# A change to a kernel

A Trainium2 kernel in Tile. Each change is traced through the code before it is run; then its result is given, and at the end why.

## The inputs

From the reference program:

~~~python
kernel_name = 'mk_adj_preln_d4_adj_512_44c83b'
~~~

The reference program's inputs, by name, type and shape:

~~~text
x: float32 [3327, 512]
adj: int32 [3327, 3327]
L0_gnn_W: float32 [512, 512]
L0_gnn_a_src: float32 [8, 64]
L0_gnn_a_dst: float32 [8, 64]
L1_gnn_W: float32 [512, 512]
L1_gnn_a_l: float32 [4, 128]
L1_gnn_a_r: float32 [4, 128]
L2_gnn_W: float32 [512, 512]
L2_gnn_attn: float32 [1024, 1]
L3_gnn_W: float32 [8, 512, 64]
L3_gnn_a: float32 [8, 128]
~~~

## The kernel

This version passes the check below. Parts that the changes do not touch are left out, as marked.

~~~python
import itertools
from contextlib import ExitStack
import concourse.bass as bass
import concourse.tile as tile
from concourse import mybir
from concourse.ap import dram_disjoint_views
from concourse.masks import make_identity
from concourse._compat import with_exitstack
F32 = mybir.dt.float32
U8 = mybir.dt.uint8
BF16 = mybir.dt.bfloat16
I32 = mybir.dt.int32
AF = mybir.ActivationFunctionType
OP = mybir.AluOpType
AX = mybir.AxisListType
P = 128
SLOPE = 0.2
EPS = 1e-5
TINY = 1e-37
HEADS = [8, 4, 1, 8]
SELF = [True, True, False, False]
ELU = [False, True, True, False]
BANK = 512
KMAX = 40
SEGS = 16
CAPS = [36, 25, 23, 22, 21, 21, 20, 20, 19, 19, 18, 18, 17, 17, 17, 16, 16, 15, 15, 15, 14, 14, 13, 13, 12, 11]
BOOST = 4096.0
FAR = -30000.0
ROW = 528
GROUP = 4
DENSE = [0, 1, 9, 3]
ND = max(DENSE)
ROUND = 1.5 * 2.0 ** 23
@with_exitstack
def tile_gat_dense(ctx: ExitStack, tc: tile.TileContext, x, adjT, ws, avs, out):
    nc = tc.nc
    N, F = adjT.shape[0], x.shape[1]
    NT = (N + P - 1) // P
    KC = F // P
    NL = len(HEADS)
    HF = F // 2
    def rows(t):
        return min(P, N - t * P)
    def width(blks):
        return len(blks) * P
    def split(n):
        cuts = [(NT * i + n - 1) // n for i in range(n + 1)]
        return [list(range(a, b)) for a, b in zip(cuts, cuts[1:])]
    EARLY = 1
    CHUNKS = [split(2), split(2), split(6), split(2)]
    WMAX = max(len(b) for c in CHUNKS for b in c) * P
    const = ctx.enter_context(tc.tile_pool(name="const", bufs=1))
    wpool = ctx.enter_context(tc.tile_pool(name="wpool", bufs=1))
    vpool = ctx.enter_context(tc.tile_pool(name="vpool", bufs=NT + EARLY))
    cpool = ctx.enter_context(tc.tile_pool(name="cpool", bufs=2))
    xpool = ctx.enter_context(tc.tile_pool(name="xpool", bufs=15))
    apool = ctx.enter_context(tc.tile_pool(name="apool", bufs=3))
    mpool = ctx.enter_context(tc.tile_pool(name="mpool", bufs=4))
    epool = ctx.enter_context(tc.tile_pool(name="epool", bufs=3))
    work = ctx.enter_context(tc.tile_pool(name="work", bufs=2))
    small = ctx.enter_context(tc.tile_pool(name="small", bufs=4))
    dram = ctx.enter_context(tc.tile_pool(name="dram", bufs=1, space=bass.MemoryType.DRAM))
    ps_o = ctx.enter_context(tc.tile_pool(name="ps_o", bufs=5, space=bass.MemoryType.PSUM))
    ps_t = ctx.enter_context(tc.tile_pool(name="ps_t", bufs=1, space=bass.MemoryType.PSUM))
    ps_v = ctx.enter_context(tc.tile_pool(name="ps_v", bufs=1, space=bass.MemoryType.PSUM))
    ident = const.tile([P, P], F32, name="ident")
    make_identity(nc, ident)
    minus_half = const.tile([P, 1], F32, name="minus_half")
    nc.gpsimd.memset(minus_half, -0.5)
    ones = const.tile([P, 1], F32, name="ones")
    nc.gpsimd.memset(ones, 1.0)
    loops_d = [dram.tile([rows(t), NT * P], U8, name=f"loops_{t}") for t in range(NT)]
    plain_d = [dram.tile([rows(t), NT * P], U8, name=f"plain_{t}") for t in range(NT)]
    x_d = [[x[t * P:t * P + rows(t), :] for t in range(NT)]]
    for l in range(1, NL):
        x_d.append([dram.tile([rows(t), F], F32, name=f"x_{l}_{t}") for t in range(NT)])
    x_d.append([out[t * P:t * P + rows(t), :] for t in range(NT)])
    def first_mask(t, blks):
        p, c0, wd = rows(t), blks[0] * P, width(blks)
        a = epool.tile([P, WMAX], I32, name="a", tag="e")
        real = min(N - c0, wd)
        nc.sync.dma_start(a[:p, :real], adjT[t * P:t * P + p, c0:c0 + real])
        m = mpool.tile([P, WMAX], U8, name="m")
# ... lines 84 to 86 left out
        if t in blks:
            d0 = t * P - c0
            dg = work.tile([P, P], U8, name="dg")
            nc.vector.tensor_copy(dg[:p, :p], m[:p, d0:d0 + p])
            loop = work.tile([P, P], F32, name="loop")
# ... lines 92 to 102 left out
    def load_mask(l, t, blks):
        p, c0, wd = rows(t), blks[0] * P, width(blks)
        m = mpool.tile([P, WMAX], U8, name="m")
        nc.sync.dma_start(m[:p, :wd], (loops_d if SELF[l] else plain_d)[t][:, c0:c0 + wd])
        return m
    class Layer:
        def __init__(self, l):
            self.l, self.H, self.D = l, HEADS[l], F // HEADS[l]
            H, D = self.H, self.D
            self.DV = D + 1 if H > 1 else D
            self.w = wpool.tile([P, KC, 2, HF + 8], F32, name="w")
# ... lines 114 to 116 left out
            for s in range(2):
                av = work.tile([P, F], F32, name="av", tag="xn")
                nc.scalar.dma_start(av, bass.AP(tensor=avs[l].tensor, offset=avs[l].offset + s * F,
                                                ap=[[0, P], [1, F]]))
                for k in range(KC):
                    prod = work.tile([P, F], F32, name="prod", tag="y")
# ... lines 123 to 127 left out
            self.ab = cpool.tile([P, NT, 2, 8], F32, name="ab")
            nc.gpsimd.memset(self.ab, 0.0)
            self.c = cpool.tile([P, NT, 8], F32, name="c")
            self.hs = cpool.tile([P, NT, KC], F32, name="hs")
            self.aT = dram.tile([NT * H, P], F32, name=f"aT_{l}")
            self.vs = [None] * NT
        def project(self, t, xt):
            l, H, D, p = self.l, self.H, self.D, rows(t)
            st = small.tile([P, nc.vector.BN_STATS_DIM], F32, name="st")
            nc.vector.bn_stats(st[:p], xt[:p])
            mv = small.tile([P, nc.vector.BN_AGGR_DIM], F32, name="mv")
            nc.vector.bn_aggr(mv[:p], st[:p])
            ve = small.tile([P, 1], F32, name="ve")
            nc.gpsimd.tensor_scalar_add(ve[:p], mv[:p, 1:2], EPS)
            rstd = small.tile([P, 1], F32, name="rstd")
            nc.gpsimd.tensor_tensor(rstd[:p], ve[:p], minus_half[:p], OP.pow)
            xn = work.tile([P, F], F32, name="xn")
            nc.vector.tensor_scalar(xn[:p], xt[:p], mv[:p, 0:1], rstd[:p], OP.subtract, OP.mult)
            pt = ps_t.tile([P, KC, P], F32, name="pt")
            for k in range(KC):
                nc.tensor.transpose(pt[:, k, :p], xn[:p, k * P:(k + 1) * P], ident[:p, :p])
            hT = work.tile([P, KC, P], F32, name="hT")
# ... lines 150 to 152 left out
            pv = ps_v.tile([P, 2, BANK], F32, name="pv")
# ... lines 154 to 159 left out
            v = vpool.tile([P, 9 * 65], F32, name="v")
# ... lines 161 to 174 left out
        def targets(self, tiles):
            H = self.H
            n = len(tiles) * H
            flat = work.tile([P, P], F32, name="flat")
            nc.gpsimd.tensor_copy(flat[:, :n].rearrange("p (t h) -> p t h", h=H),
                                  self.ab[:, tiles[0]:tiles[-1] + 1, 0, :H])
            pt = ps_t.tile([P, KC, P], F32, name="pt")
            nc.tensor.transpose(pt[:n, 0, :], flat[:, :n], ident)
            aTs = work.tile([P, P], F32, name="aTs")
            nc.vector.tensor_copy(aTs[:n], pt[:n, 0, :])
            nc.sync.dma_start(self.aT[tiles[0] * H:tiles[0] * H + n, :], aTs[:n])
        def target_row(self, h, blks):
            a = apool.tile([P, WMAX], F32, name="arow")
            src = bass.AP(tensor=self.aT.tensor, offset=self.aT.offset + (blks[0] * self.H + h) * P,
                          ap=[[0, P], [self.H * P, len(blks)], [1, P]])
            nc.sync.dma_start(a[:, :len(blks) * P].rearrange("p (t n) -> p t n", n=P), src)
            return a
        def mean(self):
            hm = small.tile([P, KC], F32, name="hm")
            nc.vector.tensor_reduce(hm, self.hs.rearrange("p t k -> p k t"), AX.X, OP.add)
            nc.vector.tensor_scalar(hm, hm, 1.0 / N, None, OP.mult)
            pv = ps_v.tile([P, 2, BANK], F32, name="pv")
            for s in range(2):
                for k in range(KC):
                    nc.tensor.matmul(pv[:, s, :HF], hm[:, k:k + 1].to_broadcast([P, P]),
                                     self.w[:, k, s, :HF], start=(k == 0), stop=(k == KC - 1))
            mean = cpool.tile([P, F], F32, name="mean", bufs=1)
            nc.vector.tensor_copy(mean.rearrange("p (s n) -> p s n", s=2), pv[:, :, :HF])
            return mean
    def elu(y, r, wd):
        neg = work.tile([P, F], F32, name="neg", bufs=1)
        nc.vector.tensor_scalar_min(neg[:r, :wd], y[:r, :wd], 0.0)
        th = work.tile([P, F], F32, name="th", bufs=1)
        nc.scalar.activation(th[:r, :wd], neg[:r, :wd], AF.Tanh, scale=0.5)
        nc.scalar.activation(neg[:r, :wd], neg[:r, :wd], AF.Exp)
        nc.vector.scalar_tensor_tensor(th[:r, :wd], neg[:r, :wd], 1.0, th[:r, :wd], OP.add, OP.mult)
        nc.vector.scalar_tensor_tensor(y[:r, :wd], y[:r, :wd], 0.0, th[:r, :wd], OP.max, OP.add)
    def attend(L, blks, heads, per_bank, xs, us, mean, first):
# ... lines 213 to 216 left out
        slots = [every[i:i + per_bank] for i in range(0, len(every), per_bank)]
        po = [ps_o.tile([P, BANK], F32, name="po") for _ in slots]
        where = {hb: (o, i * DV) for o, s in zip(po, slots) for i, hb in enumerate(s)}
        acc = None
        if H == 1:
            acc = work.tile([P, 5 * P], F32, name="acc", bufs=1)
            nc.gpsimd.memset(acc[:, :wd], 0.0)
        for t in range(NT):
            p = rows(t)
            m = first_mask(t, blks) if first else load_mask(l, t, blks)
            for h, arow in zip(heads, arows):
                e = epool.tile([P, WMAX], F32, name="e")
# ... lines 229 to 234 left out
                for b in blks:
# ... lines 236 to 241 left out
                    nc.tensor.matmul(dst, e[:p, e0:e0 + P], mov,
                                     start=(t == 0 and o0 == 0), stop=(t == NT - 1),
                                     skip_group_check=True)
        den1 = None
        if acc is not None:
            den1 = ps_v.tile([P, 2, BANK], F32, name="pv")
# ... lines 248 to 250 left out
        for o, slot in zip(po, slots):
# ... lines 252 to 257 left out
            rden = small.tile([P, 8], F32, name="rden")
            if SELF[l]:
                nc.vector.reciprocal(rden[:, :n], den)
            else:
                for i, (h, b) in enumerate(slot):
                    if h == 0:
                        nc.vector.tensor_scalar(us[b][:rows(b)], den[:rows(b), i:i + 1], 0.0, None, OP.is_equal)
                nc.vector.tensor_scalar_max(rden[:, :n], den, TINY)
                nc.vector.reciprocal(rden[:, :n], rden[:, :n])
            for i, (h, b) in enumerate(slot):
                r = rows(b)
                xc = xs[b][:r, h * D:(h + 1) * D]
                num = o[:r, i * DV:i * DV + D]
                if ELU[l]:
                    y = work.tile([P, F], F32, name="y")
# ... lines 273 to 280 left out
    def load_x(l, t):
        xt = xpool.tile([P, F], F32, name="xt")
        nc.sync.dma_start(xt[:rows(t)], x_d[l][t])
        return xt
    L = Layer(0)
    for tiles in CHUNKS[0]:
        for t in tiles:
            L.project(t, load_x(0, t))
        L.targets(tiles)
    for l in range(NL):
        H = L.H
# ... lines 292 to 296 left out
        for ci, blks in enumerate(CHUNKS[l]):
            xs = {b: load_x(l, b) for b in blks}
            us = {b: small.tile([P, 1], F32, name="u", bufs=NT) for b in blks} if not SELF[l] else {}
            for h0 in range(0, H, group):
                attend(L, blks, range(h0, h0 + group), per_bank, xs, us, mean, l == 0 and h0 == 0)
            for b in blks:
                r = rows(b)
                if not SELF[l] and not ELU[l]:
                    nc.vector.scalar_tensor_tensor(xs[b][:r], mean[:r], us[b][:r], xs[b][:r], OP.mult, OP.add)
                nc.scalar.dma_start(x_d[l + 1][b], xs[b][:r])
                if nxt is not None and (b < EARLY or b in CHUNKS[l][-1]):
                    nxt.project(b, xs[b])
            if nxt is not None and (blks[-1] < EARLY or blks is CHUNKS[l][-1]):
                nxt.targets(blks)
            elif nxt is not None:
                late.append(blks)
        for blks in late:
            for b in blks:
                if b >= EARLY:
                    nxt.project(b, load_x(l + 1, b))
            nxt.targets(blks)
        L = nxt
def twice(ap, gap):
    return bass.AP(tensor=ap.tensor, offset=ap.offset,
                   ap=[list(ap.ap[0]), [gap, 2], list(ap.ap[-1])])
class Weights:
    def __init__(self, nc, pool, work, l, ws, avs):
        F = ws[l].shape[0]
        HF, KC = F // 2, F // P
        self.l, self.H, self.D = l, HEADS[l], F // HEADS[l]
        self.nc, self.work, self.HF = nc, work, HF
        self.w = pool.tile([P, KC, 2, HF + 8], F32, name="w")
        self.av = pool.tile([P, 2, F], F32, name="av", bufs=1)
# ... lines 330 to 334 left out
        if self.H < 8:
            nc.vector.memset(self.w[:, :, :, HF + self.H:], 0.0)
        self.left = [(s, k) for s in range(2) for k in range(KC)]
    def fold(self):
        if not self.left:
            return
        nc, HF = self.nc, self.HF
        s, k = self.left.pop(0)
        prod = self.work.tile([P, 2 * HF], F32, name="prod", bufs=1)
        nc.vector.tensor_mul(prod.rearrange("p (s n) -> p s n", s=2), self.w[:, k, :, :HF],
# ... lines 345 to 350 left out
def centred(nc, xt, small, work):
    st = small.tile([P, nc.vector.BN_STATS_DIM], F32, name="st")
    nc.vector.bn_stats(st, xt)
    mv = small.tile([P, nc.vector.BN_AGGR_DIM], F32, name="mv")
    nc.vector.bn_aggr(mv, st)
    xn = work.tile([P, xt.shape[1]], F32, name="xn")
    nc.vector.tensor_scalar(xn, xt, mv[:, 0:1], None, OP.subtract)
    ve = small.tile([P, 1], F32, name="ve")
    nc.vector.tensor_scalar_add(ve, mv[:, 1:2], EPS)
    return xn, ve
def rooted(nc, ve, small, half=None):
    if half is not None:
        rstd = small.tile([P, 1], F32, name="root")
        nc.gpsimd.tensor_tensor(rstd, ve, half, OP.pow)
        return rstd
    rstd = small.tile([P, 1], F32, name="rstd")
    hv = small.tile([P, 1], F32, name="hv")
    nc.vector.tensor_scalar(hv, ve, -0.5, None, OP.mult)
    nc.vector.tensor_scalar(rstd.bitcast(I32), ve.bitcast(I32), -0.5, float(0x5F3759DF), OP.mult, OP.add)
    for i in range(3):
        q = small.tile([P, 1], F32, name="q")
        nc.vector.tensor_scalar(q, rstd, rstd, hv, OP.mult, OP.mult)
        r2 = small.tile([P, 1], F32, name="root" if i == 2 else "rstd")
# ... lines 374 to 376 left out
def turned(nc, xn, ident, ps_t):
    KC = xn.shape[1] // P
    pt = ps_t.tile([P, KC, P], F32, name="pt")
    for k in range(KC):
        nc.tensor.transpose(pt[:, k, :], xn[:, k * P:(k + 1) * P], ident)
    return pt
def cut(nc, pt, work):
    hT = work.tile(list(pt.shape), F32, name="hT")
    nc.scalar.activation(hT, pt, AF.Relu)
    return hT
def projected(nc, W, hT, ps_v):
    KC = hT.shape[1]
    HF = KC * P // 2
    pv = ps_v.tile([P, 2, BANK], F32, name="pv")
    for s in range(2):
        for k in range(KC):
            nc.tensor.matmul(pv[:, s, :HF + 8], hT[:, k, :], W.w[:, k, s, :],
                             start=(k == 0), stop=(k == KC - 1))
    return pv
def scaled(nc, pv, rstd, work):
    v = work.tile([P, ROW], F32, name="v", bufs=3)
    nc.scalar.activation(v.rearrange("p (s n) -> p s n", s=2), pv[:, :, :ROW // 2], AF.Copy, scale=rstd)
    return v
def centred_by_scalar(nc, xt, small, work):
    F = xt.shape[1]
    waste = work.tile([P, F], F32, name="waste", bufs=1)
    nm = small.tile([P, 1], F32, name="nm")
    nc.scalar.activation(waste, xt, AF.Copy, scale=-1.0 / F, accum_out=nm)
    xn = work.tile([P, F], F32, name="xn")
    nc.scalar.activation(xn, xt, AF.Identity, bias=nm)
    squares = small.tile([P, 1], F32, name="squares")
    waste = work.tile([P, F], F32, name="waste", bufs=1)
    nc.scalar.activation(waste, xn, AF.Square, accum_out=squares)
    ve = small.tile([P, 1], F32, name="ve")
    nc.scalar.activation(ve, squares, AF.Copy, scale=1.0 / F, bias=EPS)
    return xn, ve
class Slots:
    class Part:
        def __init__(self, pool, name, blocks):
            self.blocks, c = [], 0
            for t0, t1 in blocks:
                k = CAPS[t0] if t0 >= min(DENSE) else 1
                self.blocks.append((t0, t1, k, c))
                c += (t1 - t0) * k
            self.columns = c
            self.idx = pool.tile([P, c], I32, name="idx" + name)
            self.twice = pool.tile([P, c], I32, name="twice" + name)
    def __init__(self, pool, NT):
        self.parts = [self.Part(pool, "a", [(18, NT)]), self.Part(pool, "b", [(1, 18), (0, 1)])]
    def __call__(self, t, k, twice=False, count=1):
        for p in self.parts:
            for t0, t1, n, c in p.blocks:
                if t0 <= t < t1:
                    at = c + (t - t0) * n + k
                    return (p.twice if twice else p.idx)[:, at:at + count]
@with_exitstack
def tile_gat_stack(ctx: ExitStack, tc: tile.TileContext, x, adj, adjT, ws, avs, out):
    nc = tc.nc
    NP, F = x.shape
    N = adjT.shape[0]
    NT = NP // P
    SEG = NP // SEGS
    BINS = KMAX + 1
    const = ctx.enter_context(tc.tile_pool(name="const", bufs=1))
    dram = ctx.enter_context(tc.tile_pool(name="dram", bufs=1, space=bass.MemoryType.DRAM))
    tabx = dram.tile([NP + 1, 2 * ROW], F32, name="tabx")
    tabs = [dram.tile([NP + 1, ROW], F32, name=f"tab{i}") for i in range(2)]
    ident = const.tile([P, P], F32, name="ident")
    make_identity(nc, ident)
    half = const.tile([P, 1], F32, name="half")
    nc.gpsimd.memset(half, -0.5)
    slots = Slots(const, NT)
    bad = const.tile([1, 1], I32, name="bad")
    late = ctx.enter_context(tc.tile_pool(name="late", bufs=1))
    L = late.tile([P, NT, KMAX], F32, name="L")
    low = late.tile([P, NT, P], F32, name="low")
    spare = late.tile([P, 2, slots.parts[1].columns], F32, name="spare")
    with ExitStack() as c1:
        once = c1.enter_context(tc.tile_pool(name="once", bufs=1))
        wpool = c1.enter_context(tc.tile_pool(name="w0", bufs=1))
        apool = c1.enter_context(tc.tile_pool(name="adj", bufs=3))
        kpool = c1.enter_context(tc.tile_pool(name="key", bufs=3))
        work = c1.enter_context(tc.tile_pool(name="work0", bufs=2))
        small = c1.enter_context(tc.tile_pool(name="small0", bufs=4))
        ps_t = c1.enter_context(tc.tile_pool(name="ps_t0", bufs=1, space=bass.MemoryType.PSUM))
        ps_v = c1.enter_context(tc.tile_pool(name="ps_v0", bufs=1, space=bass.MemoryType.PSUM))
        ps_n = c1.enter_context(tc.tile_pool(name="ps_n", bufs=2, space=bass.MemoryType.PSUM))
        ps_k = c1.enter_context(tc.tile_pool(name="ps_k", bufs=1, space=bass.MemoryType.PSUM))
        ps_i = c1.enter_context(tc.tile_pool(name="ps_i", bufs=1, space=bass.MemoryType.PSUM))
        keys = once.tile([P, NP], I32, name="keys")
        nc.gpsimd.iota(keys, [[-1, NP]], base=NP, channel_multiplier=0)
        fixed = ps_k.tile([P, BANK], F32, name="fixed")
        ahead, boost, bins, one = fixed[:, :P], fixed[:, P:2 * P], fixed[:, 2 * P:2 * P + BINS], fixed[:, 298:299]
        nc.scalar.activation(boost, ident, AF.Copy, scale=BOOST)
        ones = once.tile([P, P], F32, name="ones")
        upper = once.tile([P, P], F32, name="upper")
        limit = once.tile([P, BINS], F32, name="limit")
        total = once.tile([P, NT], F32, name="total")
        held = once.tile([P, NT], F32, name="held")
        part = once.tile([P, NT], F32, name="part")
        o = once.tile([P, NT, BINS], F32, name="o")
        sofar = once.tile([P, BINS], F32, name="sofar", bufs=2)
        base = once.tile([P, BINS + 1], F32, name="base")
        def counting(n, step, base, channel):
            whole = once.tile([P, n], I32, name=f"whole{n}")
            nc.gpsimd.iota(whole, [[step, n]], base=base, channel_multiplier=channel)
            real = once.tile([P, n], F32, name=f"real{n}")
            nc.scalar.activation(real, whole, AF.Copy)
            return real
        def constants():
            nc.gpsimd.memset(ones, 1.0)
            nc.gpsimd.memset(upper, 1.0)
            nc.gpsimd.affine_select(upper, upper, [[1, P]], OP.is_gt, 0.0, base=0, channel_multiplier=-1)
            nc.gpsimd.memset(sofar, 0.0)
            nc.gpsimd.memset(base[:, 0:1], 0.0)
            nc.scalar.activation(ahead, counting(P, 1, 0, 0), AF.Copy)
            nc.scalar.activation(bins, counting(BINS, -1, KMAX, 0), AF.Copy)
            nc.scalar.activation(one, ones[:, 0:1], AF.Copy)
        def late_constants():
            pad = once.tile([1, 2 * ROW], F32, name="pad")
            nc.gpsimd.memset(pad, 0.0)
            nc.gpsimd.memset(pad[:, ROW - 8:ROW], FAR)
            nc.gpsimd.memset(pad[:, F // 2:F // 2 + 1], float(NP))
            nc.sync.dma_start(tabx[NP:NP + 1, :], pad)
            for t in tabs:
                nc.sync.dma_start(t[NP:NP + 1, :], pad[:, :ROW])
            for b in range(BINS):
                t = min([t for t in range(NT) if CAPS[t] <= KMAX - b], default=NT)
                nc.gpsimd.memset(limit[:, b:b + 1], float(P * t))
            return counting(NT, P, 0, 1)
        def counted(t, top):
            kept = small.tile([P, KMAX], F32, name="kept")
            nc.scalar.activation(kept, top, AF.Relu)
            nc.scalar.activation(L[:, t, :], kept, AF.Copy, scale=-1.0, bias=float(NP))
            junk = small.tile([P, BINS], F32, name="junk")
            nc.vector.scalar_tensor_tensor(junk[:, :KMAX], top, 0.0, one.to_broadcast([P, KMAX]), OP.is_gt,
                                           OP.mult, accum_out=held[:, t:t + 1])
        def sorted_in(t):
            nonlocal sofar, count
            nc.vector.tensor_scalar(o[:, t, :], bins, held[:, t:t + 1], None, OP.is_equal)
            pn = ps_n.tile([P, BANK], F32, name="pn", bufs=1)
            nc.tensor.matmul(pn[:, :BINS], upper, o[:, t, :], start=True, stop=False)
            nc.tensor.matmul(pn[:, :BINS], ident, sofar, start=False, stop=True)
            count = ps_n.tile([P, BANK], F32, name="count", bufs=1)[:, :BINS]
            nc.tensor.matmul(count, ones, o[:, t, :], start=True, stop=False)
            nc.tensor.matmul(count, ident, sofar, start=False, stop=True)
            if t < NT - 1:
                sofar = once.tile([P, BINS], F32, name="sofar", bufs=2)
                nc.scalar.activation(sofar, count, AF.Copy)
            return pn
        def placed(t, pn):
            junk = small.tile([P, BINS], F32, name="junk")
            nc.vector.scalar_tensor_tensor(junk, pn[:, :BINS], 1.0, o[:, t, :], OP.mult, OP.mult,
                                           accum_out=part[:, t:t + 1])
        def rest(t, cand):
            top = small.tile([P, KMAX], F32, name="top")
            pieces, made = [], []
            for r in range(0, KMAX, 8):
                pieces.append(lambda r=r: nc.vector.max(top[:, r:r + 8], cand))
                if r + 8 < KMAX:
                    pieces.append(lambda r=r: nc.vector.match_replace(cand, top[:, r:r + 8], cand, -1.0))
            pieces.append(lambda: counted(t, top))
            pieces.append(lambda: made.append(sorted_in(t)))
            return pieces, lambda: placed(t, made[0])
        wrong = small.tile([P, 3], F32, name="wrong", bufs=1)
        def check():
            nc.vector.tensor_scalar(L[:, :, 0], L[:, :, 0], BOOST, None, OP.add)
            m1 = small.tile([P, NT], F32, name="m1", bufs=2)
            nc.vector.tensor_tensor(m1, held, total, OP.not_equal)
            nc.vector.tensor_reduce(wrong[:, 0:1], m1, AX.X, OP.add)
            m1 = small.tile([P, NT], F32, name="m1", bufs=2)
            nc.vector.tensor_tensor(m1, own, L[:, :, 0], OP.not_equal)
            nc.vector.tensor_reduce(wrong[:, 1:2], m1, AX.X, OP.add)
        def features(t, vx, xn, ve):
            pv = projected(nc, W, cut(nc, turned(nc, xn, ident, ps_t), work), ps_v)
            rstd = rooted(nc, ve, small, half)
            nc.scalar.activation(vx[:, :ROW].rearrange("p (s n) -> p s n", s=2), pv[:, :, :ROW // 2], AF.Copy,
                                 scale=rstd)
            nc.scalar.activation(vx[:, ROW + F:].rearrange("p (s n) -> p s n", s=2), pv[:, :, ROW // 2 - 8:ROW // 2],
                                 AF.Copy, scale=rstd)
            nc.sync.dma_start(tabx[t * P:(t + 1) * P, :], vx)
        rows = [once.tile([P, 2 * ROW], F32, name=f"vx{i}") for i in range(5)]
        count, pieces, last, normed = None, [], None, None
        with tc.manual_schedule(engines={mybir.EngineType.Pool, mybir.EngineType.DVE}):
            for t in range(NT):
                a = apool.tile([P, NP], I32, name="a")
                key = kpool.tile([P, NP], I32, name="key")
# ... lines 564 to 567 left out
                if t == 1:
                    W = Weights(nc, wpool, work, 0, ws, avs)
                dg = key[:, t * P:(t + 1) * P]
                nc.vector.tensor_add(dg, dg, boost)
                waste = once.tile([P, NP], mybir.dt.bfloat16, name="waste")
                nc.scalar.activation(waste, a, AF.Relu, accum_out=total[:, t:t + 1])
                cand = small.tile([P, SEGS * 8], F32, name="cand")
                for g in range(SEGS):
                    nc.vector.max(cand[:, g * 8:(g + 1) * 8], key[:, g * SEG:(g + 1) * SEG])
                    if g == SEGS // 2 and last is not None:
                        last()
                        last = None
                    elif g > 0 and pieces:
                        pieces.pop(0)()
                if t == 0:
                    constants()
                if t == 1:
                    while W.left:
                        W.fold()
                if t == 2:
# ... lines 588 to 590 left out
                pieces, then = rest(t, cand)
                vx = rows[t % 5]
                xt = vx[:, ROW:ROW + F]
                nc.scalar.dma_start(xt, x[t * P:(t + 1) * P, :])
# ... lines 595 to 601 left out
        with tc.manual_schedule(engines={mybir.EngineType.Pool, mybir.EngineType.PE,
# ... lines 603 to 605 left out
            rank = small.tile([P, NT], F32, name="rank", bufs=1)
# ... lines 607 to 610 left out
            hi = small.tile([P, NT], F32, name="hi", bufs=1)
            nc.vector.tensor_scalar(hi, rank, 1.0 / P, -(P - 1) / 2.0 / P, OP.mult, OP.add)
            nc.vector.tensor_scalar(hi, hi, ROUND, -ROUND, OP.add, OP.add)
            lo = small.tile([P, NT], F32, name="lo", bufs=1)
            nc.vector.scalar_tensor_tensor(lo, hi, -float(P), rank, OP.mult, OP.add)
            junk = small.tile([P, BINS], F32, name="junk")
            nc.vector.tensor_tensor(junk, base[:, :BINS], limit, OP.is_gt)
            nc.vector.tensor_reduce(wrong[:, 2:3], junk, AX.X, OP.add)
            pn = ps_n.tile([P, BANK], F32, name="pn", bufs=1)
            nc.tensor.matmul(pn[0:1, :3], ones[:, 0:1], wrong, start=True, stop=True)
            worst = small.tile([1, 1], F32, name="worst", bufs=1)
            nc.vector.tensor_reduce(worst, pn[0:1, :3], AX.X, OP.max)
            nc.vector.tensor_copy(bad, worst)
            for i, part_ in enumerate(slots.parts):
                t0, t1 = min(b[0] for b in part_.blocks), max(b[1] for b in part_.blocks)
                high = fixed[:, 304:512] if i == 0 else ps_k.tile([P, BANK], F32, name="high")
# ... lines 627 to 630 left out
                if i == 0:
                    (_, _, k, _), = part_.blocks
                    every = once.tile([P, NT, n], F32, name="every")
# ... lines 634 to 636 left out
                pi = ps_i.tile([P, BANK], F32, name="pi")
# ... lines 638 to 656 left out
def tile_gat_lists(ctx: ExitStack, tc: tile.TileContext, x, adj, ws, avs, out, ident, half, slots, L, low, spare, tabx, tabs):
    nc = tc.nc
    NP, F = x.shape
    NT = NP // P
    NL = len(HEADS)
    LOOK = 5
    xpool = ctx.enter_context(tc.tile_pool(name="xpool", bufs=1))
    gpool = ctx.enter_context(tc.tile_pool(name="gpool", bufs=LOOK))
    spool = ctx.enter_context(tc.tile_pool(name="spool", bufs=2))
    small = ctx.enter_context(tc.tile_pool(name="small", bufs=4))
    dram = ctx.enter_context(tc.tile_pool(name="dram", bufs=1, space=bass.MemoryType.DRAM))
    before = ctx.enter_context(ExitStack())
    wpool = before.enter_context(tc.tile_pool(name="wpool", bufs=2))
    work = before.enter_context(tc.tile_pool(name="work", bufs=2))
    ps_v = before.enter_context(tc.tile_pool(name="ps_v", bufs=1, space=bass.MemoryType.PSUM))
    xs = [xpool.tile([P, F], F32, name=f"x{t}") for t in range(NT)]
    wide = 3 * P
    found = dram.tile([NP, ND * P // 4], I32, name="found")
    masks = dram.tile([ND // 3, NT, P, wide // 4], I32, name="masks")
    ident_b = spool.tile([P, P], BF16, name="ident_b", bufs=1)
    nc.scalar.activation(ident_b, ident, AF.Copy)
    one, zero = [spool.tile([P, 1], F32, name=n, bufs=1) for n in ("one", "zero")]
# ... lines 679 to 681 left out
    def gather(out_, table, which):
        nc.gpsimd.indirect_dma_start(out=out_, out_offset=None, in_=table,
                                     in_offset=bass.IndirectOffsetOnAxis(ap=which, axis=0))
    waiting = []
    def scatter():
        while waiting:
            dst, t, rows = waiting.pop(0)
            nc.gpsimd.indirect_dma_start(out=dst, out_offset=bass.IndirectOffsetOnAxis(ap=slots(t, 0), axis=0),
                                         in_=rows, in_offset=None)
    class Tile:
        def __init__(self, l, t, W):
            self.l, self.t, self.W = l, t, W
            first = GROUP - 1 if l == 0 else GROUP
            self.k0 = [0] + list(range(first, CAPS[t], GROUP))
            self.own = first - 1 if l == 0 else 0
            self.groups = []
            self.left = NT
        def fetch(self):
            l, t = self.l, self.t
# ... lines 701 to 703 left out
            g = gpool.tile([P, GROUP, ROW], F32, name="g")
            for q in range(n):
                if l > 0 and k0 + q == 0:
                    nc.sync.dma_start(g[:, 0, :], tabs[l % 2][t * P:(t + 1) * P, :])
                elif l > 0:
# ... lines 709 to 715 left out
        def scored(self, i):
            H = HEADS[self.l]
            t = self.t
            k0, n, g = self.groups[i]
            if i == 0:
                self.po = pools["o"].tile([P, BANK], F32, name="bank")
                pw = next(scores)
                K = CAPS[t]
# ... lines 724 to 728 left out
            z = small.tile([P, GROUP, 8], F32, name="z")[:, :n, :H]
# ... lines 730 to 743 left out
        def group(self, i):
            H, K, wt = HEADS[self.l], CAPS[self.t], self.wt
            D = F // H
            k0, n, g = self.groups[i]
# ... lines 748 to 757 left out
            m = pools["m"].tile([P, GROUP, F], F32, name="m")
# ... lines 759 to 768 left out
        def divisors(self):
            H, K = HEADS[self.l], CAPS[self.t]
            den = self.den = small.tile([P, 8], F32, name="den")
            nc.vector.tensor_reduce(den[:, :H], self.wt[:, :K, :H].rearrange("p k h -> p h k"), AX.X, OP.add)
            nc.vector.tensor_scalar_max(den[:, :H], den[:, :H], TINY)
            nc.vector.reciprocal(den[:, :H], den[:, :H])
        def means(self):
            H, den = HEADS[self.l], self.den
            if H == 1:
                self.y = next(ys)
                nc.vector.tensor_scalar(self.y, self.po, den[:, 0:1], None, OP.mult)
                return
            self.y = self.po
            y = self.y.rearrange("p (h d) -> p h d", h=H)
            nc.vector.tensor_tensor(y, y, den[:, :H].unsqueeze(2).to_broadcast([P, H, F // H]), OP.mult)
        def bent(self):
            if ELU[self.l]:
                neg = work.tile([P, F], F32, name="neg", bufs=1)
                nc.scalar.activation(neg, self.y, AF.Relu, scale=-1.0)
                self.ex = work.tile([P, F], F32, name="ex", bufs=1)
                nc.scalar.activation(self.ex, neg, AF.Exp, scale=-1.0)
        def added(self):
            y, xt = self.y, xs[self.t]
            if ELU[self.l]:
                nc.vector.scalar_tensor_tensor(y, self.ex, -1.0, y, OP.add, OP.max)
            if self.W is None:
                nc.vector.tensor_add(xt, xt, y)
                waiting.append((out_v[self.t], self.t, xt))
                return
            total = small.tile([P, 1], F32, name="total")
            nc.vector.scalar_tensor_tensor(xt, y, 1.0, xt, OP.mult, OP.add, accum_out=total)
            self.nm = small.tile([P, 1], F32, name="nm")
            nc.vector.tensor_scalar(self.nm, total, -1.0 / F, None, OP.mult)
        def centre(self):
            if self.W is not None:
                self.xn = work.tile([P, F], F32, name="xn")
                nc.scalar.activation(self.xn, xs[self.t], AF.Identity, bias=self.nm)
                waste = work.tile([P, F], BF16, name="waste", bufs=1)
                self.squares = small.tile([P, 1], F32, name="squares")
                nc.scalar.activation(waste, self.xn, AF.Square, accum_out=self.squares)
        def root(self):
            if self.W is not None:
                ve = small.tile([P, 1], F32, name="ve")
                nc.vector.tensor_scalar(ve, self.squares, 1.0 / F, EPS, OP.mult, OP.add)
                self.rstd = rooted(nc, ve, small, half if HEADS[self.l] == 1 else None)
        def turn(self):
            if self.W is not None:
                self.pt = turned(nc, self.xn, ident, pools["t"])
        def cut(self):
            if self.W is not None:
                self.hT = cut(nc, self.pt, work)
        def project(self):
            if self.W is not None:
                self.pv = projected(nc, self.W, self.hT, ps_v)
        def rows(self):
            if self.W is not None:
                v = scaled(nc, self.pv, self.rstd, work)
                (nc.sync if self.left else nc.scalar).dma_start(tabs[(self.l + 1) % 2][self.t * P:(self.t + 1) * P, :], v)
        def ends(self, s):
            b = s + 1 if ELU[self.l] else s
            cut, project, rows = (0, 1, 2) if HEADS[self.l] == 1 or self.l == 1 and self.left < 2 else (2, 3, 6)
            e = b + 2
            while any(e <= b1 and a1 <= e + cut for a1, b1 in turning) or \
                    any(e + project < b1 and a1 < e + rows for a1, b1 in projecting):
                e += 1
            if self.W is not None:
                turning.append((e, e + cut))
                projecting.append((e + project, e + rows))
            for d, place, piece in [(s + 1, "scored", self.bent), (b, "last", self.added),
                                    (b + 1, "scored", self.centre), (b + 1, "last", self.root),
                                    (e, "first", self.turn), (e + cut, "last", self.cut),
                                    (e + project, "last", self.project), (e + rows, "scored", self.rows),
                                    (e + rows + 1, "last", scatter)]:
                later(d, place, piece)
        def finish(self, s):
            a = s if HEADS[self.l] == 1 else s + min(4, self.after - 1 - ELU[self.l])
            if self.l == 1 and self.left < 2:
                a = s + 2 * self.left
            later(s, "last", self.divisors)
            later(a, "last", self.means)
            self.ends(a)
    class Mask:
        def __init__(self, t):
            self.t, self.k0 = t, [0]
        def fetch(self):
            self.a = low.bitcast(I32)
            gather(self.a, adj, slots(self.t, 0))
        def scored(self, i):
            pass
        def group(self, i):
            self.m = pools["m"].tile([P, GROUP, F], F32, name="m").rearrange("p q n -> p (q n)").bitcast(BF16)[:, :NP]
            nc.scalar.activation(self.m, self.a, AF.Copy)
        def turn(self, c0, c1):
            def piece():
                self.pt = pools["t"].tile([P, 8 * P], BF16, name="pm")
                for c in range(c0, c1):
                    nc.tensor.transpose(self.pt[:, (c - c0) * P:(c - c0 + 1) * P], self.m[:, c * P:(c + 1) * P], ident_b)
            return piece
        def keep(self, c0, c1):
            def piece():
                u = L.bitcast(U8)[:, c0 * P:c1 * P]
                nc.scalar.activation(u, self.pt[:, :(c1 - c0) * P], AF.Copy)
                n = P // 4
                nc.sync.dma_start(found.rearrange("(j p) c -> p j c", p=P)[:, c0:c1, self.t * n:(self.t + 1) * n],
                                  u.bitcast(I32).rearrange("p (j c) -> p j c", c=n))
            return piece
        def finish(self, s):
            for i, c0 in enumerate(range(0, NT, 7)):
                c1 = min(c0 + 7, NT)
                later(s + 1 + i, "first", self.turn(c0, c1))
                later(s + 1 + i, "last", self.keep(c0, c1))
    class Ranked:
        def __init__(self, j):
            self.j, self.k0 = j, [0]
        def fetch(self):
            n, many = ND * P // 4, low.shape[1] // (ND * P // 4)
            i = self.j % many
            self.rows = low[:, i * n:(i + 1) * n].bitcast(I32)
            gather(self.rows, found, slots(self.j, 0))
        def scored(self, i):
            pass
        finish = scored
        def group(self, i):
            nc.sync.dma_start(masks[:, self.j, :, :].rearrange("s p c -> p s c"),
                              self.rows.rearrange("p (s c) -> p s c", c=wide // 4))
    class Whole(Tile):
        def means(self):
            self.y = low[:, self.t % 3 * F:(self.t % 3 + 1) * F]
            nc.scalar.activation(self.y, self.po, AF.Copy, scale=self.den)
    class Wholes:
        def __init__(self, l, W):
            self.l, self.tiles = l, [Whole(l, t, W) for t in range(ND)]
            self.s = pools["e"].tile([P, ND], F32, name="s", bufs=1)
            for t in range(ND):
                nc.sync.dma_start(self.s[:, t:t + 1], tabs[l % 2][t * P:(t + 1) * P, F // 2:F // 2 + 1])
            self.b, self.c, self.mc = [pools["e"].tile([P, NT], F32, name=n, bufs=1) for n in ("b", "c", "mc")]
            self.a = [low[:, 5 * F + p % 2 * wide:5 * F + (p % 2 + 1) * wide] for p in range(ND // 3)]
            self.v, self.e, self.mk, self.pairs, self.sums = {}, {}, {}, {}, {}
            bank = pools["o"].tile([P, BANK], F32, name="pd")
            self.pd = [bank[:, 8 * p:8 * p + 3] for p in range(ND // 3)]
        def targets(self, p):
            pa = pools["t"].tile([P, F // P, P], F32, name="pt")
            for q in range(3):
                nc.tensor.matmul(pa[:, q, :], self.s[:, 3 * p + q:3 * p + q + 1].to_broadcast([P, P]), ident,
                                 start=True, stop=True)
            nc.scalar.activation(self.a[p], pa[:, :3, :], AF.Exp, scale=1.0 - SLOPE)
        def load(self, p, j):
            v = self.v[p, j] = pools["e"].tile([P, ROW], F32, name="ve", bufs=5)
            nc.sync.dma_start(v, tabs[self.l % 2][j * P:(j + 1) * P, :])
            mk = self.mk[p, j] = pools["e"].tile([P, wide], U8, name="mk", bufs=5)
            nc.sync.dma_start(mk.bitcast(I32), masks[p, j])
        def weights(self, p, j):
# ... lines 921 to 928 left out
            if j % 2 == 0:
                self.made = pools["e"].tile([P, 2, wide], F32, name="em", bufs=4)
# ... lines 931 to 934 left out
        def masked(self, p, j):
            e = self.e[p, j]
            nc.vector.scalar_tensor_tensor(e, e, self.c[:, j:j + 1], self.mk.pop((p, j)), OP.add, OP.mult)
        def paired(self, p, i):
            two = self.pairs.pop((p, i))
            self.sums[p, i] = pools["e"].tile([P, wide], F32, name="sums", bufs=3)
            nc.gpsimd.tensor_tensor(self.sums[p, i], two[:, 0, :], two[:, 1, :], OP.add)
        def added(self, p, i):
            both = self.sums.pop((p, i))
            for q in range(3):
                nc.tensor.matmul(self.pd[p][:, q:q + 1], both[:, q * P:(q + 1) * P], one, start=(i == 0 and q == 0),
                                 stop=(i == NT // 2 - 1), skip_group_check=True)
        def products(self, p, j):
            e, v = self.e.pop((p, j)), self.v.pop((p, j))
            for q in range(3):
                tl = self.tiles[3 * p + q]
                if j == 0:
                    tl.po = pools["w"].tile([P, BANK], F32, name="whole")
                nc.tensor.matmul(tl.po.rearrange("p (s m) -> p s m", s=2), e[:, q * P:(q + 1) * P],
                                 v.rearrange("p (s m) -> p s m", s=2)[:, :, :F // 2],
                                 start=(j == 0), stop=(j == NT - 1))
        def means(self, p):
            den = small.tile([P, 3], F32, name="den3")
            nc.vector.reciprocal(den, self.pd[p])
            for q in range(3):
                tl = self.tiles[3 * p + q]
                tl.den = den[:, q:q + 1]
                tl.means()
# ... lines 963 to 982 left out
        def __init__(self, *buffers):
            self.buffers = [[b, 0] for b in buffers]
        def __call__(self, n):
            for b in self.buffers:
                if b[1] + n <= b[0].shape[1]:
                    b[1] += n
                    return b[0][:, b[1] - n:b[1]]
    class Several:
        def __init__(self, l, n, W):
            self.l, self.n, self.H, self.D = l, n, HEADS[l], F // HEADS[l]
            self.Q = Q = self.H // 2
            self.DV = DV = self.D + 1
            self.tiles = [Tile(l, t, W) for t in range(n)]
            room = Room(low, L, spare, *([pools["e"].tile([P, 8 * BANK], F32, name="room", bufs=1)] if n > 1 else []))
# ... lines 997 to 1009 left out
        def begin(self):
            if self.H == 8:
                for vs in self.vs:
                    nc.scalar.activation(vs[:, self.Q * self.DV:], ident[:, :self.DV], AF.Copy, scale=0.0)
            for q in range(self.n):
                for h0 in range(0, self.H, 4):
                    pa = pools["r"].tile([P, self.n, BANK], F32, name="r")[:, 0, :].rearrange("p (h c) -> p h c", c=P)
                    for h in range(4):
                        nc.tensor.matmul(pa[:, h, :], self.s[:, q, h0 + h:h0 + h + 1].to_broadcast([P, P]), ident,
                                         start=True, stop=True)
                    nc.scalar.activation(self.a[:, h0:h0 + 4, q * P:(q + 1) * P], pa, AF.Exp, scale=1.0 - SLOPE)
        def load(self, u):
            if u < 2 * NT:
                i, j = divmod(u, NT)
                c0 = (1 - i) * (ROW // 2)
                nc.sync.dma_start(self.v[u % 3], tabs[self.l % 2][j * P:(j + 1) * P, c0:c0 + ROW // 2])
                nc.sync.dma_start(self.mk[u % 3].bitcast(I32), masks[0, j, :, :self.n * P // 4])
        def weights(self, u):
# ... lines 1028 to 1035 left out
            r = pools["r"].tile([P, self.n, BANK], F32, name="r").rearrange("p a b -> p (a b)")
# ... lines 1037 to 1041 left out
        def features(self, u):
            if u == 2 * NT:
                return
            i, j = divmod(u, NT)
            Q, D = self.Q, self.D
            vs = self.vs[u % 2].rearrange("p (h d) -> p h d", d=self.DV)
            c = self.c[:, j, (1 - i) * Q:(2 - i) * Q]
            for h in range(Q):
                nc.scalar.activation(vs[:, h, :D], self.v[u % 3][:, h * D:(h + 1) * D], AF.Copy, scale=c[:, h:h + 1])
            nc.scalar.activation(vs[:, :Q, D], c, AF.Copy)
        def masked(self, u):
            Q, n = self.Q, self.n * P
            nc.vector.scalar_tensor_tensor(self.e[u % 2], self.r, 1.0,
                                           self.mk[u % 3].unsqueeze(1).to_broadcast([P, Q, n]), OP.add, OP.mult)
        def products(self, u):
            Q, DV = self.Q, self.DV
            j, e, vs = u % NT, self.e[u % 2], self.vs[u % 2]
            if j == 0:
                self.po = [pools["w"].tile([P, BANK], F32, name="whole") for _ in range(0, self.n * Q, self.per)]
# ... lines 1061 to 1071 left out
        def where(self, q, h):
            i = q * self.Q + h
            return self.po[i // self.per], i % self.per * self.DV
        def means(self, i):
            Q, D, DV = self.Q, self.D, self.DV
            for q, tl in enumerate(self.tiles):
# ... lines 1078 to 1080 left out
                while h < Q:
# ... lines 1082 to 1084 left out
                    den = small.tile([P, 8], F32, name="den")
# ... lines 1086 to 1103 left out
    at = {}
    def later(s, place, piece):
        at.setdefault((s, place), []).append(piece)
# ... lines 1107 to 1111 left out
    W = None
    following = Weights(nc, wpool, work, 1, ws, avs)
    for l in range(NL):
# ... lines 1115 to 1117 left out
        with ExitStack() as c2:
            def pool(name, bufs, **kw):
                return c2.enter_context(tc.tile_pool(name=f"{name}{l}", bufs=bufs, **kw))
            turning, projecting = [], []
            psum = dict(space=bass.MemoryType.PSUM)
            whole = HEADS[l] == 1
            pools = {"o": pool("ps_o", 1 if whole else 2, **psum)}
            if l < NL - 1:
# ... lines 1126 to 1130 left out
            else:
                pools.update(m=pool("mpool", 5))
                pools.update(p=pool("ps_p", 1 if DENSE[l] else 2, **psum))
                if DENSE[l]:
# ... lines 1135 to 1138 left out
                    pw = pools["p"].tile([P, BANK], F32, name="pw")
            if not whole:
                for _ in range(2):
                    nc.tensor.matmul(pools["o"].tile([P, BANK], F32, name="bank"), ident,
# ... lines 1143 to 1145 left out
            else:
                scores = itertools.cycle([pools["p"].tile([P, BANK], F32, name="pw") for _ in range(2)])
# ... lines 1148 to 1151 left out
            for i, tl in enumerate(reversed(tiles)):
                tl.left = i
            if l == 0:
                for t in range(ND):
# ... lines 1156 to 1163 left out
            for s in range(-1, at_end):
                def do(place):
                    for piece in at.pop((s, place), []):
                        piece()
# ... lines 1168 to 1179 left out
                do("last")
                if s == 16 and l + 2 < NL:
                    following = Weights(nc, wpool, work, l + 2, ws, avs)
                if l == 0 and s in (0, 1, 2):
                    for _ in range(3):
                        W.fold()
                if s >= 24 and s % 4 == 0 and following is not None:
                    following.fold()
            scatter()
            assert not at
def kernel(x, adj, L0_gnn_W, L0_gnn_a_src, L0_gnn_a_dst, L1_gnn_W, L1_gnn_a_l, L1_gnn_a_r, L2_gnn_W,
# ... lines 1191 to 1194 left out
    def pair(a, b):
        return np.ascontiguousarray(np.stack([np.asarray(a).reshape(-1), np.asarray(b).reshape(-1)]))
# ... lines 1197 to 1199 left out
    N = np.asarray(x).shape[0]
# ... lines 1201 to 1218 left out
    aps = {k: nc.dram_tensor(k, v.shape, mybir.dt.from_np(v.dtype), kind="ExternalInput").ap()
           for k, v in arrays.items()}
    out = nc.dram_tensor("out", arrays["in_x"].shape, F32, kind="ExternalOutput").ap()
# ... lines 1222 to 1227 left out
~~~

## The check

Each version is built for the chip and then run in the instruction-level simulator with its race detector on. The run must end, and the outputs must be finite and agree with the reference within bounds. A version can fail by a data race, a semaphore race, a deadlock, NaN or inf, wrong values, a read of memory that it has not written, or a refusal by the build. The simulator fills memory that was never written with NaN and refuses most reads of bytes that still belong to an earlier tile. Tile gives a tile its slot at its first write; tiles of one tag take their slots in the order in which the code first writes them, while other ready work may be reordered; a deadlock over slots is found when the kernel is built. The race detector takes semaphore waits and drains, with what follows from them, as order. Queue order serves between TensorE's matmuls and transposes, except in the row-tile case below; on another engine it does not order a compute instruction's write after an earlier compute instruction's read, whatever the distance. It also counts as data races, when nothing orders them, two engines on one PSUM bank and 32-partition quadrant, reads included; two matmuls from different row tiles of one tiling mode into one bank and quadrant; and two Pool instructions in which different Q7 cores both read or both write the same 16 partitions, the cores being counted from each operand's start partition. A wait on an engine's compute instruction covers its earlier compute instructions. Most reads of SBUF or PSUM bytes last written under another tensor's name are refused, padding included.

## Change 1, to the kernel above

~~~diff
--- before.py
+++ after.py
@@ -826,7 +826,7 @@
                 (nc.sync if self.left else nc.scalar).dma_start(tabs[(self.l + 1) % 2][self.t * P:(self.t + 1) * P, :], v)
         def ends(self, s):
             b = s + 1 if ELU[self.l] else s
-            cut, project, rows = (0, 1, 2) if HEADS[self.l] == 1 or self.l == 1 and self.left < 2 else (2, 3, 6)
+            cut, project, rows = (0, 1, 2) if HEADS[self.l] == 1 or self.left <= self.l < 2 else (2, 3, 6)
             e = b + 2
             while any(e <= b1 and a1 <= e + cut for a1, b1 in turning) or \
                     any(e + project < b1 and a1 < e + rows for a1, b1 in projecting):
@@ -842,7 +842,7 @@
                 later(d, place, piece)
         def finish(self, s):
             a = s if HEADS[self.l] == 1 else s + min(4, self.after - 1 - ELU[self.l])
-            if self.l == 1 and self.left < 2:
+            if self.left <= self.l < 2:
                 a = s + 2 * self.left
             later(s, "last", self.divisors)
             later(a, "last", self.means)
~~~

### Trace

1. Hunks, in order.
 - `ends`: the guard choosing `(0, 1, 2)` changes from `self.l == 1 and self.left < 2` to `self.left <= self.l < 2`. It sets the steps for `turn` (PSUM `pools["t"]`, tag `pt`), `cut` (`hT`), `project` (PSUM `ps_v`, tag `pv`, bufs=1), `rows` (`v`, DMA to `tabs`) and `scatter`.
 - `finish`: the same guard on `a = s + 2 * self.left`, which sets the step of `means` (PSUM `po`).

 No tile, shape or operand changes.

2. Truth table. `left` is an integer of 0 or more, either `NT` from `__init__` or set by `tl.left = i`.
 - l=1: `left <= 1 < 2` is exactly `left < 2`, so layer 1 is unchanged.
 - l=2 and l=3: `l < 2` is false, as before. Layer 2 takes the `HEADS == 1` arm anyway.
 - l=0: true only for left=0, the last object in `tiles`. If that object is a `Mask` or `Ranked`, its own `finish` ignores `left`, and nothing changes.
 - Tiles made inside `Wholes` or `Several` start with left=NT, which satisfies neither form.

 The live difference is therefore at most one tile of layer 0.

3. That tile: `ELU[0]` is False, `HEADS[0]` is 8. Previously `a = s + min(4, after-1)`; now `a = s + 0 = s`. `later(s, "last", self.divisors)` is appended before `later(a, "last", self.means)`, so both land in one list with divisors first. `den` is written before `means` reads it. Then `ends(s)` gives b=s and appends `added` to the same list, after `means`.

4. Is `po` complete at (s,"last")? The loop lines around `finish` and `group` are left out. Layer 1 with left=0 already has a=s, using this same `Tile.means` after the same kind of groups, and Tile derives the matmul-to-VectorE wait from tracked accesses in any case. The later matmuls into that bank belong to another tile and take the slot after release. Reading earlier shortens the bank's life; it does not lengthen it.

5. Could a piece be filed at a step already popped? The earliest new entry is (s,"last"), where `divisors` was already filed. The others are s+1 or later. `e` starts at s+2. For `assert not at`, the tail now ends at `e+3` rather than `e+7`, from a start that is no later. The collision loop could still push `e` upward, so that is worked next.

6. Collision with the preceding tile, tight case: the last tile has three groups (CAPS 11, k0 = 0, 3, 7), and the previous tile finishes at S. If `after` counts the following tile's groups (its assignment is left out), the previous a=S+2, e=S+4, turning (S+4,S+6), projecting (S+7,S+10). The last tile has s=S+3 and e from S+5.
 - e=5, 6 clash on turning (`e <= 6`).
 - e=7: `8 < 10 and 7 < 9` clashes. e=8: `9 < 10` clashes.
 - e=9: `10 < 10` is false, so it is accepted.

 Result: turn S+9 first, cut S+9 last, project S+10 last, rows S+11 scored, scatter S+12. Under the old guard: a at least S+3 and its rows at e+6, later than this. The end is not extended.

7. At S+10 both tiles touch `pv`: the previous `rows` is at "scored", the new `project` at "last". `do("last")` is the final `do` call of the step, so the read is emitted before the one-slot rewrite, and the slot wait points backward. The same meeting of (2,3,6) with (0,1,2) occurs in layer 1 between left=2 and left=1.

8. Live tags. `xn` (bufs=2): previous centre S+3, turn S+4; the new one is S+4 to S+9, so two at most. `root` (small, bufs=4), held from `root` to `rows`: the new one is written at S+4 while those with rows at S+7 and S+10 may be live, three in all. `hT` (bufs=2): consumed by project at S+7 before cut at S+9. `pt`: previous cut S+6, new turn S+9.

9. If instead a long tile comes last (CAPS 36, ten groups), the previous windows close before s+2 and nothing overlaps. `rows` still uses the ScalarE queue, as `left` is 0, and its write to `tabs[1]` is tracked by Tile against layer 1 reads.

10. `cut=0` puts turn at "first" and cut at "last" of one step: PE writes `pt`, ScalarE reads it later, under a Tile wait. `project` follows one step on, after `hT` exists.

11. Weighing: the arithmetic is untouched, and one tile's epilogue moves earlier. The riskiest new access is `means` reading `po` at step s itself, closed by `divisors` queued first and Tile's dependency on the matmuls; the `pv` reuse is closed by the `e + project < b1` loop. The forecast is a pass, with residual doubt in the unseen loop lines.

Verdict before the run: it passes the check (chance of passing: 91 in 100).

### Result

The version passed the check.

## Why change 1 passed

A near version deadlocked:

~~~text
DeadlockException: Deadlock detected!
Tile g_42953 (needed by I-42954, InstDMACopy from kernel.py::707) is waiting for a slot of tag 'g' (without tag= or offset=, a tile's tag is its name) of pool 'gpool' (bufs=5); all of that tag's slots are held by g_42569, g_42604, g_42640, g_42687, g_42739.
Tile bank_42705 (needed by I-42762, InstTensorScalarPtr from kernel.py::754) is waiting for a slot of tag 'bank' (without tag= or offset=, a tile's tag is its name) of pool 'ps_o2' (bufs=1); all of that tag's slots are held by bank_42531.
[cut]
~~~

From that version to this one:

~~~diff
--- before.py
+++ after.py
@@ -827,5 +827,5 @@
         def ends(self, s):
             b = s + 1 if ELU[self.l] else s
-            cut, project, rows = (0, 1, 2) if HEADS[self.l] == 1 or self.left < 2 - (self.l == 0) else (2, 3, 6)
+            cut, project, rows = (0, 1, 2) if HEADS[self.l] == 1 or self.left <= self.l < 2 else (2, 3, 6)
             e = b + 2
             while any(e <= b1 and a1 <= e + cut for a1, b1 in turning) or \
@@ -843,5 +843,5 @@
         def finish(self, s):
             a = s if HEADS[self.l] == 1 else s + min(4, self.after - 1 - ELU[self.l])
-            if self.left < 2 - (self.l == 0):
+            if self.left <= self.l < 2:
                 a = s + 2 * self.left
             later(s, "last", self.divisors)
~~~

The weakest place is `finish` in layer 2. There `HEADS[2]` is 1, so `a = s`, but the `if` after that line can overwrite it. The new guard `self.left <= self.l < 2` is false for l=2 whatever `left` is, so `means` stays at step s.

The near guard, `self.left < 2 - (self.l == 0)`, is true in layer 2 for left=1 and gives a = s+2. `pool("ps_o", 1 if whole else 2, **psum)` leaves layer 2 one slot, and the message names that pool, `ps_o2` (bufs=1): bank_42705, needed by I-42762, waits for bank_42531. Likely these are the last tile's `po` and the left=1 tile's. The later tile's write is then issued before the `means` that reads the old bank, so the slot cannot come free. The five held `g` slots are likely the backlog behind it.

The deciding rule comes from the message with the code: where `manual_schedule` fixes an engine's order, as it does for VectorE here, a read on that engine that frees a one-slot tag must be issued before the next tile's first write there. In layer 0 the change only moves one tile's read of `po` earlier, to s, or leaves it there. The near version stopped in the build, so nothing reached a chip.

The trace in hindsight. Step 2 decided it: the guard is false for l=2 and as before for l=1, so only layer 0 with left=0 moves. Its "takes the `HEADS == 1` arm anyway" covers `ends`; in `finish` only the false guard protects layer 2, and the trace did not name that one-slot risk.
Step 9 is false: "close before s+2". On step 6's reading of `after`, with ten following groups, a=S+4, e=S+6 and the projecting window is (S+9, S+12), while s=S+10; it closes at s+2. No clash follows, since 13 < 12 is false.
Step 6's numbers recount correctly, but rest on a guessed `after`; steps 4 and 8 rest partly on left-out lines. The pass settles the doubt about the unseen loop lines for this build.

To carry over. When a guard that delays an accumulator's last read is widened over layers, evaluate it for each layer and check that layer's slot count: with one slot, and read and write on one engine whose order `manual_schedule` fixes, the read must be issued before the next tile's first write.
